# A change to a kernel

A Trainium2 kernel in raw Bass. Each change is traced through the code before it is run; then its result is given, and at the end why.

## The inputs

From the reference program:

~~~python
kernel_name = 'mk_conv_preact_d2_conv_nhwc64_r2_232b6f'
~~~

The reference program's inputs, by name, type and shape:

~~~text
x: float32 [8, 128, 128, 32]
L0_conv_w15: float32 [5, 5, 96, 32]
L0_conv_b15: float32 [32]
L0_conv_w25: float32 [5, 5, 32, 32]
L0_conv_b25: float32 [32]
L0_conv_w13: float32 [3, 3, 96, 32]
L0_conv_b13: float32 [32]
L0_conv_w23: float32 [3, 3, 32, 32]
L0_conv_b23: float32 [32]
L0_conv_w12: float32 [2, 2, 96, 32]
L0_conv_b12: float32 [32]
L0_conv_w22: float32 [2, 2, 32, 32]
L0_conv_b22: float32 [32]
L0_conv_wd1: float32 [3, 3, 32, 32]
L0_conv_bd1: float32 [32]
L0_conv_wd2: float32 [3, 3, 32, 32]
L0_conv_bd2: float32 [32]
L0_conv_wd3: float32 [3, 3, 32, 32]
L0_conv_bd3: float32 [32]
L0_conv_wca: float32 [1, 1, 32, 96]
L0_conv_bca: float32 [96]
L0_conv_wcb: float32 [3, 3, 128, 32]
L0_conv_bcb: float32 [32]
L0_conv_bn_gamma: float32 [32]
L0_conv_bn_beta: float32 [32]
L0_conv_bn_mean: float32 [32]
L0_conv_bn_var: float32 [32]
L0_conv_whf: float32 [1, 1, 96, 32]
L0_conv_bhf: float32 [32]
L1_conv_codebook: float32 [512, 32]
~~~

## The kernel

This version passes the check below. Parts that the changes do not touch are left out, as marked.

~~~python
import numpy as np
import concourse.bass as bass
from concourse import mybir
from concourse.alu_op_type import AluOpType as ALU
from contextlib import ExitStack
ACT = mybir.ActivationFunctionType
F32 = mybir.dt.float32
F32R = mybir.dt.float32r
U32 = mybir.dt.uint32
P = 128
IMAGES, HEIGHT, WIDTH, CH = 8, 128, 128, 32
CODES = 512
ROWS = HEIGHT // 2
COLS = WIDTH // 2
BLK = 4
JN = COLS // BLK
PAD = 2
RP = ROWS + 2 * PAD
HALF = JN // 2
MAP = JN * ROWS
XCHUNKS = 8
CW = WIDTH // XCHUNKS * CH
SIDE_LL = 3
TILES = WIDTH
JTILES = TILES // JN
CTILES = TILES // XCHUNKS
XTURN = 10
LEAD, REAR = 9, 16
BANKS = 4
PARTS = 3
STACKED = 16 * BLK
KST = PARTS * CH + 2
LEAK = 0.3
PRIMED = 1
GN_EPS, BN_EPS = 1e-5, 1e-3
LL, HL, LH, HH = range(4)
BANDS = (LH, HL, HH)
CONVS = {
    "w15": (3, (-2, -1, 0, 1, 2), (-2, -1, 0, 1, 2)),
    "w13": (3, (-1, 0, 1), (-1, 0, 1)),
    "w25": (1, (-2, -1, 0, 1, 2), (-2, -1, 0, 1, 2)),
    "w12": (3, (0, 1), (0, 1)),
    "w23": (1, (-1, 0, 1), (-1, 0, 1)),
    "w22": (1, (0, 1), (0, 1)),
    "wd1": (1, (-2, 0, 2), (-2, 0, 2)),
    "wd2": (1, (-2, 0, 2), (-2, 0, 2)),
    "wd3": (1, (-2, 0, 2), (-2, 0, 2)),
    "wca": (3, (0,), (0,)),
    "wcb": (4, (-1, 0, 1), (-1, 0, 1)),
    "whf": (3, (0,), (0,)),
}
OWN, EDGE, LEFT, RIGHT = range(4)
KINDS = {"w15": (OWN, EDGE), "w13": (OWN, LEFT, RIGHT), "w25": (OWN, EDGE), "w12": (OWN, RIGHT),
         "w23": (OWN, EDGE), "w22": (OWN, EDGE), "wd1": (OWN, EDGE), "wd2": (OWN, EDGE), "wd3": (OWN, EDGE),
         "wca": (OWN,), "wcb": (OWN, LEFT, RIGHT), "whf": (OWN,)}
PACKED = {"w23": ((-1, False), (0, True)), "w22": ((0, True),)}
def row_offsets(name, kind):
    if kind == EDGE and name in PACKED:
        return [off for off, _ in PACKED[name]]
    return CONVS[name][1]
def maps_of(name, kind):
    return range(CONVS[name][0] if kind in (OWN, EDGE) else 1)
def weight_slots():
    slots, first = {}, {}
    for name in CONVS:
        first[name] = len(slots)
        for kind in KINDS[name]:
            for m in maps_of(name, kind):
                for ky in range(len(row_offsets(name, kind))):
                    slots[name, m, kind, ky] = len(slots)
    first["end"] = len(slots)
    return slots, first
SLOTS, FIRST = weight_slots()
NW = FIRST["end"]
ORDER = ["w15", "w13", "w25", "w12", "w23", "w22", "wd1", "wd2", "wd3"]
GROUP = {}
for _n in ORDER:
    for _h in range(2):
        GROUP[_n, _h] = len(GROUP)
for _m in range(3):
    for _h in range(2):
        GROUP["wca", _m, _h] = len(GROUP)
for _n in ("whf", "wcb"):
    for _h in range(2):
        GROUP[_n, _h] = len(GROUP)
NG = len(GROUP)
RING = 4
assert NG % RING == 0
COL = {n: i for i, n in enumerate(["b15", "b13", "b12", "b25", "b23", "b22", "bd1", "bd2", "bd3", "bca0", "bca1",
                                   "bca2", "bcb", "bn_gamma", "bn_beta", "bn_mean", "bn_var", "bhf"])}
def bank_turns():
    turns = []
    for c in range(XCHUNKS):
        turns.append(("ychunk", c))
        for t in range(c * CTILES, (c + 1) * CTILES):
            if t % CTILES == XTURN:
                turns.append(("xchunk", c))
            if t == TILES - 4:
                turns.append(("mean1",))
            if t == TILES - 2:
                turns.append(("var1",))
            turns.append(("tile", t))
    return turns
TURNS = bank_turns()
BANK = {x: i % BANKS for i, x in enumerate(TURNS)}
RUN_ENDS = [x[1] for x, y in zip(TURNS, TURNS[1:] + [("end",)]) if x[0] == "tile" and y[0] not in ("tile", "ychunk")]
def make_plan():
    plan = []
    for n in ORDER:
        pairs = [(kind, half) for kind in KINDS[n] for half in range(2)]
        if n == "w22":
            pairs.sort(key=lambda x: x[1])
        for kind, half in pairs:
            for m in maps_of(n, kind):
                for ky in range(len(row_offsets(n, kind))):
                    plan.append(("mm", n, half, m, kind, ky))
    for m in range(3):
        for half in range(2):
            plan.append(("mm", "wca", half, m, OWN, 0))
    for m in range(4):
        if m == 3:
            plan += [("mm", "whf", half, 2, OWN, 0) for half in range(2)]
        for half in range(2):
            for ky in range(3):
                plan.append(("mm", "wcb", half, m, OWN, ky))
        if m in (1, 2):
            plan += [("mm", "whf", half, m - 1, OWN, 0) for half in range(2)]
        plan.append(("cbmap", m))
    for half in range(2):
        for kind in (LEFT, RIGHT):
            for ky in range(3):
                plan.append(("mm", "wcb", half, 0, kind, ky))
    at = {LEAD: [("mean2",)], LEAD + 6: [("var2",)], LEAD + 9: [("bias2",)], LEAD + 10: [("side",)]}
    places = [i for i in range(LEAD + 12, len(plan) - REAR)
              if not (plan[i][1] in ("w22", "wd1", "wd2", "wd3") and plan[i][4] != OWN and plan[i][2] == 1)]
    for k, x in enumerate(TURNS):
        at.setdefault(places[k * len(places) // len(TURNS)], []).append(x)
    out = []
    for i, x in enumerate(plan):
        out += at.get(i, [])
        out.append(x)
    return out
PLAN = make_plan()
MAKER = {"w25": "w15", "w23": "w13", "w22": "w12", "wd2": "wd1", "wd3": "wd2", "wca": "wd3"}
LEAKY = ORDER
HAS_EDGE = ["w15", "w13", "w12", "wd1", "wd2"]
def last_products():
    seen = {}
    for i, x in enumerate(PLAN):
        if x[0] == "mm":
            key = ("wca", x[3], x[2]) if x[1] == "wca" else (x[1], x[2])
            seen.setdefault(key, []).append(i)
    return {k: (v[0], v[-1]) for k, v in seen.items()}
SPAN = last_products()
MAP_DONE = [max(j for j in range(i) if PLAN[j][0] == "mm") for i, x in enumerate(PLAN) if x[0] == "cbmap"]
EDGES = ((slice(0, P // 2), slice(1, JN), slice(0, JN - 1)),
         (slice(P // 2, P), slice(0, JN - 1), slice(1, JN)))
SIDES = ((0, slice(P - CH, P), slice(0, JN - 1), slice(1, JN)),
         (1, slice(0, CH), slice(1, JN), slice(0, JN - 1)))
def wait(eng, sem, value):
    if not isinstance(value, int) or value > 0:
        eng.wait_ge(sem, value)
def wait_apart(eng, sem, value, passed):
    wait(eng, sem, value)
    eng.sem_inc(passed, 1)
def conv_vq_kernel(nc, x, weights, params, codes4, codebook, ident, group_mean, part_mask, out):
    ctx = ExitStack()
    with ctx:
        def sb(name, shape, dt=F32):
            return ctx.enter_context(nc.sbuf_tensor(name, shape, dt))
        def sem(name):
            return ctx.enter_context(nc.semaphore(name))
        w_sb = sb("w_sb", [P, NW, P])
        prm = sb("prm", [P, len(COL)])
        idn = sb("idn", [P, P])
        gmean = sb("gmean", [P, P])
# ... lines 177 to 189 left out
        brest = sd[:, :].rearrange("p s j e i -> p (s j e i)")
        bands = [sb(f"bands{i}", [P, 2, JN, 2, ROWS]) for i in range(2)]
        hf = [[sb(f"hf{m}{k}", [P, JN, RP]) for k in range(2)] for m in range(3)]
        lln = sb("lln", [P, JN, RP])
        side = [sb(f"side{k}", [P, JN, RP]) for k in range(2)]
        ha = [sb(f"ha{k}", [P, JN, RP]) for k in range(2)]
        hb = [sb(f"hb{k}", [P, JN, RP]) for k in range(2)]
        br = [sb(f"br{m}", [P, JN, ROWS]) for m in range(3)]
        z = sb("z", [P, 2, HALF, ROWS])
        hsum = sb("hsum", [P, JN, ROWS])
        ync = sb("ync", [P, 2, CW])
        vqc = sb("vqc", [P, 2, CW])
# ... lines 202 to 224 left out
        ring = [ctx.enter_context(nc.psum_tensor(f"ring{i}", [P, HALF, ROWS], F32)) for i in range(RING)]
        score = [ctx.enter_context(nc.psum_tensor(f"score{i}", [P, CODES], F32)) for i in range(4)]
# ... lines 227 to 245 left out
        s_hfw = sem("s_hfw")
# ... lines 247 to 251 left out
        s_phf = sem("s_phf")
        s_pside = sem("s_pside")
        s_cbmap = sem("s_cbmap")
        s_band = sem("s_band")
# ... lines 256 to 262 left out
        s_yl = sem("s_yl")
        s_ysth = sem("s_ysth")
# ... lines 265 to 267 left out
        s_yT = sem("s_yT")
# ... lines 269 to 279 left out
        LEAKY_TILE = {"w15": ha, "w13": hb, "w12": ha, "wd1": ha, "wd2": hb, "wd3": ha}
# ... lines 281 to 283 left out
        def rounds(eng, body):
            body(0, 0, True, False, True)
            for b in range(1, IMAGES - 1):
                body(b, b % 2, True, True, True)
            body(IMAGES - 1, 1, True, True, False)
            body(IMAGES, 0, False, True, False)
        def own(tile, half, rows=slice(PAD, PAD + ROWS)):
            return tile[:, half * HALF:(half + 1) * HALF, rows]
        def raw(par, slot):
            return bands[par][:, slot // 2, :, slot % 2, :]
        @block.sync
        def _(sp):
            def load(b, k):
                wait(sp, s_xord, XCHUNKS * b + k - 1)
                for e in range(2):
                    sp.dma_start(xnat[e * ROWS:(e + 1) * ROWS, k % 2, :],
                                 xv[b, e, :, k * CW:(k + 1) * CW] if isinstance(b, int) else
                                 xv[bass.ds(b, 1), e, :, k * CW:(k + 1) * CW].rearrange("b i n -> (b i) n")
                                 ).then_inc(s_x[k % 2], 16)
            def store(v, c):
                sp.wait_ge(s_add, PRIMED + XCHUNKS * v + c + 1)
                for e in range(2):
                    sp.dma_start(ov[v, e, :, c * CW:(c + 1) * CW] if isinstance(v, int) else
                                 ov[bass.ds(v, 1), e, :, c * CW:(c + 1) * CW].rearrange("b i n -> (b i) n"),
                                 vqc[e * ROWS:(e + 1) * ROWS, c % 2, :]).then_inc(s_store[c % 2], 16)
# ... lines 309 to 315 left out
            def stack(v, j):
                if j >= 2:
                    wait_apart(sp, s_tile, TILES * v + JTILES * (j - 1), s_passed[2])
                sp.wait_ge(s_yl, JN * v + j + 1)
                for g in range(BLK):
                    sp.dma_start(yst[CH:2 * CH, j % 2, g].bitcast(F32),
                                 yl[g * CH:(g + 1) * CH, j % 2].bitcast(F32)).then_inc(s_yst[j % 2], 16)
            def body(b, par, conv, quant, nxt):
                early = 4 if quant else XCHUNKS
                if nxt:
# ... lines 326 to 340 left out
        def _(pe):
            def transpose4(dst, src, last):
                for n in range(4):
                    t = nc.tensor.transpose(dst[:, n * P:(n + 1) * P], src(n), idn[:, :])
                t.then_inc(last, 1)
            def bank_free(v, turn, quant, nxt):
                u = TURNS.index(turn) - BANKS
                while u >= 0:
# ... lines 349 to 355 left out
                    if what == "tile" and quant:
                        pe.wait_ge(s_idx, TILES * v + k + 1)
                        return
                    if what in ("mean1", "var1") and nxt:
                        pe.wait_ge((s_dev if what == "mean1" else s_veps)[0], v + 3)
                        return
                    u -= BANKS
                if quant:
                    pe.wait_ge(s_parts, v + 1)
            def xchunk(b, k, bank):
                pe.wait_ge(s_xord, XCHUNKS * b + k + 1)
                transpose4(score[bank], lambda n: xord[:, k % 2, n * P:(n + 1) * P], s_xT)
            def combine(which, src, bank, ready, n, done):
                pe.wait_ge(ready, n + 1)
                nc.tensor.matmul(score[bank][:, 0:1], gmean[:, :], src, start=True, stop=True).then_inc(done, 1)
            def mean(which, n, bank):
                combine(which, mv[which][:, 0:1], bank, s_agg[which], n, s_mean[which])
            def var(which, n, bank):
                combine(which, vsum[which][:, :], bank, s_dev[which], n, s_var[which])
            def bias2(v):
                pe.wait_ge(s_neg, v + 1)
                pe.wait_ge(s_cbs, v + 1)
                nc.tensor.matmul(score[2][:, :], factors[:, :], cbs[:, :], start=True, stop=True)\
                    .then_inc(s_bias, 1)
            def yview(par, wp, j):
                return bands[par][:, wp, j].rearrange("p e i -> p (e i)")
            def ychunk(v, par, c):
                transpose4(score[BANK["ychunk", c]], lambda n: yview(par, n % 2, 2 * c + n // 2), s_yT)
            def tile(v, t):
                j = t // JTILES
                if t % JTILES == 0:
                    pe.wait_ge(s_ysth, 2 * (JN * v + j + 1))
                    pe.wait_ge(s_yst[j % 2], STACKED * ((JN // 2) * v + j // 2 + 1))
                wp, g = t % JTILES // BLK, t % BLK
                nc.tensor.matmul(score[BANK["tile", t]][:, :], yst[0:KST, j % 2, g, wp], cst[0:KST, :],
                                 start=True, stop=True).then_inc(s_tile, 1)
            def source(n, m, kind):
                if kind in (LEFT, RIGHT):
                    return side[kind - LEFT]
                if n == "wcb" and m == 0:
                    return lln
                if n == "wcb":
                    return hf[m - 1][0]
                if n in ("w15", "w13", "w12", "whf"):
                    return hf[m][kind]
                return {"w25": ha, "w23": hb, "w22": ha, "wd1": hb, "wd2": ha, "wd3": hb, "wca": ha}[n][kind]
            def inputs_ready(b, n, half, m, kind):
                if n == "w15" and half == 0:
                    pe.wait_ge(s_hfw, 6 * b + (m + 1 if kind == 0 else m + 4))
                elif n == "w13" and kind == LEFT and half == 0:
                    pe.wait_ge(s_side, b + 1)
                elif n in MAKER and m == 0:
                    if kind == 0:
                        pe.wait_ge(s_leaky, len(LEAKY) * 2 * b + GROUP[MAKER[n], half] + 1)
                    elif half == 0:
                        pe.wait_ge(s_edge, len(HAS_EDGE) * b + HAS_EDGE.index(MAKER[n]) + 1)
                elif n == "wd1":
                    if kind == 0:
# ... lines 414 to 416 left out
                elif n == "wcb":
                    if kind != OWN:
                        if kind == LEFT and half == 0:
                            pe.wait_ge(s_pside, b + 1)
                    elif m == 0:
                        if half == 0:
# ... lines 423 to 427 left out
            def product(i, b, n, half, m, kind, ky, seen):
# ... lines 429 to 431 left out
                if i == first:
                    wait(pe, s_free, NG * b + g - (RING - 1))
                if (n, half, m, kind) not in seen:
                    seen.add((n, half, m, kind))
# ... lines 436 to 445 left out
                elif i in MAP_DONE:
                    t.then_inc(s_cbmap, 1)
            def body(b, par, conv, quant, nxt):
                seen, v = set(), b - 1
                for i, step in enumerate(PLAN):
# ... lines 451 to 453 left out
                    elif quant and what == "mean2":
                        wait(pe, s_veps[0], b + 1 if conv else b)
                        wait(pe, s_idx, TILES * v)
                        mean(1, v, 0)
                    elif quant and what == "var2":
# ... lines 459 to 470 left out
                    elif nxt and what == "mean1":
                        bank_free(v, step, quant, nxt)
                        mean(0, b + 1, BANK[step])
                    elif nxt and what == "var1":
                        bank_free(v, step, quant, nxt)
                        var(0, b + 1, BANK[step])
            pe.wait_ge(s_ident, 16)
            for k in range(XCHUNKS):
                if k >= BANKS:
                    pe.wait_ge(s_xev, k - BANKS + 1)
                xchunk(0, k, k % BANKS)
            pe.wait_ge(s_const, 16 * 4)
            pe.wait_ge(s_init, 1)
# ... lines 484 to 487 left out
        def _(act):
            def load_weights(names):
                for n in names:
                    hi = min([f for f in FIRST.values() if f > FIRST[n]])
                    act.dma_start(w_sb[:, FIRST[n]:hi, :], weights[:, FIRST[n]:hi, :]).then_inc(s_w[n], 16)
            def col(name):
                return prm[:, COL[name]:COL[name] + 1]
            def edge_copy(tiles):
                for p, src, dst in EDGES:
                    t = nc.scalar.copy(tiles[1][p, dst, PAD:PAD + ROWS], tiles[0][p, src, PAD:PAD + ROWS])
                return t
            def packed_copy(tiles, both):
                near = (0, 3) if both else (0,)
                for group in near:
                    src, dst = EDGES[group // 2][1:]
                    for shift in range(2):
                        to = abs(group - shift)
                        t = nc.scalar.copy(tiles[1][to * CH:(to + 1) * CH, dst, PAD:PAD + ROWS],
                                           tiles[0][group * CH:(group + 1) * CH, src,
                                                    PAD + shift:PAD + shift + ROWS])
                return t
            def evacuate(b, key):
                g = GROUP[key]
                n, half = key[0], key[-1]
                bank = ring[g % RING]
                act.wait_ge(s_grp, NG * b + g + 1)
                if n in LEAKY:
                    wait(act, s_leaky, len(LEAKY) * 2 * b + g - 1)
                    nc.scalar.activation(z[:, g % 2], bank[:, :, :], ACT.Identity, bias=col("b" + n[1:]))\
                        .then_inc(s_free, 1)
                    if half == 1 and n in HAS_EDGE:
                        act.wait_ge(s_leaky, len(LEAKY) * 2 * b + g + 1)
                        fill = packed_copy(LEAKY_TILE[n], n == "w13") if n in ("w13", "w12") else \
                            edge_copy(LEAKY_TILE[n])
                        fill.then_inc(s_edge, 1)
                    if half == 1 and n == "w22":
                        act.wait_ge(s_sum, 2 * b + 2)
                        edge_copy(hb).then_inc(s_yedge, 1)
                elif n == "wca":
                    m = key[1]
                    nc.scalar.activation(br[m][:, half * HALF:(half + 1) * HALF, :], bank[:, :, :],
                                         ACT.Sigmoid, bias=col(f"bca{m}")).then_inc(s_free, 1)
                elif n == "whf":
                    t = nc.scalar.activation(br[2][:, half * HALF:(half + 1) * HALF, :], bank[:, :, :],
                                             ACT.Identity, bias=bhfh[:, :], scale=0.5)
                    t.then_inc(s_free, 1)
                else:
                    nc.scalar.activation(br[0][:, half * HALF:(half + 1) * HALF, :], bank[:, :, :],
                                         ACT.Identity, bias=bnbh[:, :], scale=bnsh[:, :])
# ... lines 537 to 539 left out
            def block_of(par, j, rows=slice(0, P)):
                return bands[par][rows, :, j].rearrange("p w e i -> p w (e i)")
            def high(v, par, j):
                act.wait_ge(s_band, v + 1)
                if j >= 2:
                    act.wait_ge(s_yl, JN * v + j - 1)
                nc.scalar.copy(yh[:, j % 2], block_of(par, j)).then_inc(s_yh, 1)
            def stack_high(v, par, j, part):
                if j >= 2:
                    act.wait_ge(s_tile, TILES * v + JTILES * (j - 1))
                for g in range(BLK):
                    t = nc.scalar.copy(yst[part * CH:(part + 1) * CH, j % 2, g],
                                       block_of(par, j, slice(g * CH, (g + 1) * CH)))
                t.then_inc(s_ysth, 1)
            def weighted_sides(b):
                for k in range(3):
                    act.wait_ge(s_phf, 6 * b + 2 * k + 2)
                    for to, near, src, dst in SIDES:
                        t = nc.scalar.copy(side[to][k * CH:(k + 1) * CH, dst, PAD:PAD + ROWS],
                                           hf[k][0][near, src, PAD:PAD + ROWS])
                t.then_inc(s_pside, 1)
            def xorder(b, k):
                act.wait_ge(s_x[k % 2], 32 * ((XCHUNKS // 2) * b + k // 2 + 1))
                wait(act, s_xT, XCHUNKS * b + k - 1)
                src = xnat[:, k % 2, :].rearrange("p (j g w c) -> p w j g c", g=4, w=2, c=CH)
                dst = xord[:, k % 2, :].rearrange("p (w j g c) -> p w j g c", w=2, g=4, c=CH)
                for w in range(2):
                    t = nc.scalar.copy(dst[:, w], src[:, w])
                t.then_inc(s_xord, 1)
            def xcopy(b, k, bank):
                act.wait_ge(s_xT, XCHUNKS * b + k + 1)
                wait(act, s_dwt, XCHUNKS * b + k - 1)
                nc.scalar.copy(xt[:, k % 2].rearrange("p w j e i -> p (w j e i)"), score[bank][:, :])\
                    .then_inc(s_xev, 1)
                if k + 2 < XCHUNKS:
                    xorder(b, k + 2)
            def ycopy(v, c):
                act.wait_ge(s_yT, XCHUNKS * v + c + 1)
                act.wait_ge(s_add, PRIMED + XCHUNKS * v + max(c - 1, 0))
                dst = ync[:, c % 2, :].rearrange("p (j g w c) -> p j w g c", g=4, w=2, c=CH)
                src = score[BANK["ychunk", c]][:, :].rearrange("p (j w g c) -> p j w g c", g=4, w=2, c=CH)
                for j in range(2):
                    t = nc.scalar.copy(dst[:, j], src[:, j])
                t.then_inc(s_yev, 1)
            def normal_ll(n, par):
                wait(act, s_cbmap, 4 * (n - 1) + 1)
                nc.scalar.activation(lln[:, :, PAD:PAD + ROWS], raw(par, LL), ACT.Identity, bias=shift1[:, :],
                                     scale=scale1[:, :]).then_inc(s_lln, 1)
            def normal_own(n, par, m):
                act.wait_ge(s_norm, n + 1)
                wait(act, s_cbmap, 4 * (n - 1) + m + 2)
                nc.scalar.activation(hf[m][0][:, :, PAD:PAD + ROWS], raw(par, BANDS[m]), ACT.Identity,
                                     bias=0.0, scale=scale1[:, :]).then_inc(s_hfw, 1)
            def normal_side(n, par):
                for to, near, src, dst in SIDES:
                    for q in range(4):
                        band = raw(par, LL if q == SIDE_LL else BANDS[q])
                        t = nc.scalar.activation(side[to][q * CH:(q + 1) * CH, dst, PAD:PAD + ROWS],
                                                 band[near, src], ACT.Identity,
                                                 bias=shift1[near, :] if q == SIDE_LL else 0.0,
                                                 scale=scale1[near, :])
                t.then_inc(s_side, 1)
            def normal_edge(n, par, m):
                for p, s, d in EDGES:
                    t = nc.scalar.activation(hf[m][1][p, d, PAD:PAD + ROWS], raw(par, BANDS[m])[p, s],
                                             ACT.Identity, bias=0.0, scale=scale1[p, :])
                t.then_inc(s_hfw, 1)
            def body(b, par, conv, quant, nxt):
                v = b - 1
                for i, step in enumerate(PLAN):
                    what = step[0]
                    if nxt and i == 0:
                        for k in range(2):
                            xorder(b + 1, k)
                    if quant and what == "mean2":
                        for j in range(2):
                            high(v, 1 - par, j)
                        for part in (0, 2):
                            stack_high(v, 1 - par, 0, part)
                    elif quant and what == "tile":
                        j, k = step[1] // JTILES, step[1] % JTILES
                        if k in (1, 3) and j + 1 < JN:
                            stack_high(v, 1 - par, j + 1, k - 1)
                        if k == JTILES // 2 and j + 2 < JN:
                            high(v, 1 - par, j + 2)
                    elif quant and what == "ychunk":
                        ycopy(v, step[1])
                    elif nxt and what == "xchunk":
                        xcopy(b + 1, step[1], BANK[step])
                    elif nxt and what == "cbmap" and step[1] == 3:
                        for m in range(3):
                            normal_own(b + 1, 1 - par, m)
# ... lines 632 to 634 left out
                    elif conv and what == "cbmap" and step[1] == 1:
                        weighted_sides(b)
                    elif conv and what == "mm":
                        for key, (_, last) in SPAN.items():
                            if last == i:
                                evacuate(b, key)
                if nxt:
                    for m in range(3):
                        normal_edge(b + 1, 1 - par, m)
            for k in range(2):
                xorder(0, k)
            for k in range(XCHUNKS):
                xcopy(0, k, k % BANKS)
                if k == 4:
                    load_weights(ORDER[:1])
            load_weights([n for n in CONVS if n != ORDER[0]])
            act.wait_ge(s_zero, 1)
            for m in range(3):
                normal_own(0, 0, m)
            normal_ll(0, 0)
            act.wait_ge(s_bn, 1)
            for m in range(3):
                normal_edge(0, 0, m)
            rounds(act, body)
        @block.vector
        def _(dve):
            def after(ins, sem, value):
                ins.then_inc(sem, 1)
                dve.wait_ge(sem, value)
            def statistics(which, n, sem, base, bank, variances):
                dve.wait_ge(s_mean[which], n + 1)
                after(nc.vector.tensor_copy(mall[which][:, :], score[bank][:, 0:1]), sem, base + 1)
                after(nc.vector.tensor_tensor(dev[which][:, :], mv[which][:, 0:1], mall[which][:, :],
                                              ALU.subtract), sem, base + 2)
                nc.vector.scalar_tensor_tensor(out=vsum[which][:, :], in0=dev[which][:, :],
                                               scalar=dev[which][:, :], in1=variances, op0=ALU.mult,
                                               op1=ALU.add).then_inc(s_dev[which], 1)
            def variance(which, n, bank):
                dve.wait_ge(s_var[which], n + 1)
                nc.vector.tensor_scalar_add(veps[which][:, :], score[bank][:, 0:1], GN_EPS).then_inc(s_veps[which], 1)
                dve.wait_ge(s_rstd[which], n + 1)
            NSTEP = 2 * XCHUNKS + 5
            def xchunk(n, par, k):
                base = NSTEP * n + 2 * k
                dve.wait_ge(s_xev, XCHUNKS * n + k + 1)
                slot = xt[:, k % 2]
                nc.vector.bn_stats(st1[:, k, :], slot.rearrange("p w j e i -> p (w j e i)"))
                wait(dve, s_dwt, XCHUNKS * n + k)
                nc.vector.tensor_tensor(sd[:, 0], slot[:, 0], slot[:, 1], ALU.add).then_inc(s_dn, 1)
                nc.vector.tensor_tensor(sd[:, 1], slot[:, 1], slot[:, 0], ALU.subtract).then_inc(s_dn, 1)
                dve.wait_ge(s_dn, base + 2)
                js = slice(2 * k, 2 * k + 2)
                pair = sd[:, :].rearrange("p s j e i -> p e j s i")
                nc.vector.tensor_tensor(bands[par][:, 0, js], pair[:, 0], pair[:, 1], ALU.add)
                nc.vector.tensor_tensor(bands[par][:, 1, js], pair[:, 1], pair[:, 0], ALU.subtract)\
                    .then_inc(s_dwt, 1)
            def aggregate1(n):
                wait_apart(dve, s_dwt, XCHUNKS * (n + 1), s_passed[0])
                nc.vector.bn_aggr(mv[0][:, :], st1[:, :, :]).then_inc(s_agg[0], 1)
            def mean1(n, bank):
                statistics(0, n, s_dn, NSTEP * n + 2 * XCHUNKS, bank, mv[0][:, 1:2])
            def var1(n, par, bank):
                variance(0, n, bank)
                wait(dve, s_side, n)
                nc.vector.tensor_scalar_mul(scale1[:, :], rstd[0][:, :], 0.5).then_inc(s_dn, 1)
                nc.vector.tensor_scalar(resid[par][:, :], rstd[0][:, :], 0.25, 0.25, ALU.mult, ALU.add)\
                    .then_inc(s_dn, 1)
                nc.vector.tensor_scalar(nresid[par][:, :], rstd[0][:, :], -0.25, -0.25, ALU.mult, ALU.add)\
                    .then_inc(s_dn, 1)
                dve.wait_ge(s_dn, NSTEP * (n + 1))
                nc.vector.tensor_scalar(shift1[:, :], mall[0][:, :], rstd[0][:, :], -2.0, ALU.mult, ALU.mult)\
                    .then_inc(s_norm, 1)
            def leaky(b, n, half):
                g = GROUP[n, half]
                js = slice(half * HALF, (half + 1) * HALF)
                dst = own(LEAKY_TILE[n][0], half) if n in LEAKY_TILE else br[("w25", "w23", "w22").index(n)][:, js, :]
                dve.wait_ge(s_free, NG * b + g + 1)
                nc.vector.scalar_tensor_tensor(out=dst, in0=z[:, g % 2], scalar=LEAK, in1=z[:, g % 2],
                                               op0=ALU.mult, op1=ALU.max).then_inc(s_leaky, 1)
            def branch_pair(b, half):
                js = slice(half * HALF, (half + 1) * HALF)
                dve.wait_ge(s_leaky, len(LEAKY) * 2 * b + GROUP["w23", half] + 1)
                nc.vector.tensor_tensor(br[0][:, js, :], br[0][:, js, :], br[1][:, js, :], ALU.add)\
                    .then_inc(s_dc, 1)
            def branch_sum(b, half):
                js = slice(half * HALF, (half + 1) * HALF)
                dve.wait_ge(s_leaky, len(LEAKY) * 2 * b + GROUP["w22", half] + 1)
                dve.wait_ge(s_dc, 2 * b + half + 1)
                nc.vector.tensor_tensor(own(hb[0], half), br[0][:, js, :], br[2][:, js, :], ALU.add)\
                    .then_inc(s_sum, 1)
            ESTEP, LSTEP, QSTEP = 6, 4, 2 + 2 + 1 + 3
            def upper_bands(b, par):
                base = ESTEP * b
                dve.wait_ge(s_side, b + 1)
                after(nc.vector.tensor_tensor(hsum[:, :, :], raw(par, HL), raw(par, HH), ALU.add), s_de, base + 1)
                after(nc.vector.tensor_tensor(raw(par, HH), raw(par, HL), raw(par, HH), ALU.subtract),
# ... lines 731 to 735 left out
                t.then_inc(s_de, 1)
                wait_apart(dve, s_de, base + 3, s_passed[0])
                after(nc.vector.bn_aggr(mvh[:, :], sth[:, :, :]), s_de, base + 4)
                after(nc.vector.scalar_tensor_tensor(out=hsq[:, :], in0=mvh[:, 0:1], scalar=mvh[:, 0:1],
                                                     in1=mvh[:, 1:2], op0=ALU.mult, op1=ALU.add), s_de, base + 5)
                nc.vector.tensor_scalar(hvar[:, :], hsq[:, :], resid[par][:, :], resid[par][:, :],
                                        ALU.mult, ALU.mult).then_inc(s_de, 1)
                dve.wait_ge(s_free, NG * b + GROUP["whf", 1] + 1)
                nc.vector.scalar_tensor_tensor(out=raw(par, LH), in0=raw(par, LH), scalar=0.25, in1=br[2][:, :, :],
                                               op0=ALU.mult, op1=ALU.add)
            def lower_bands(b, par, half):
                js = slice(half * HALF, (half + 1) * HALF)
                base = LSTEP * (2 * b + half)
                low, high = raw(par, LL)[:, js], raw(par, LH)[:, js]
                dve.wait_ge(s_free, NG * b + GROUP["wcb", half] + 1)
                after(nc.vector.tensor_tensor(br[0][:, js, :], br[0][:, js, :], br[1][:, js, :], ALU.mult),
                      s_dl, base + 1)
# ... lines 753 to 758 left out
            def finish(v, par):
                base = QSTEP * v
                wait_apart(dve, s_dl, LSTEP * 2 * (v + 1), s_passed[0])
                nc.vector.bn_aggr(mv[1][:, :], st2[:, :, :]).then_inc(s_agg[1], 1)
                for out_lh, res in ((raw(par, LL), nresid), (raw(par, LH), resid)):
                    t = nc.vector.scalar_tensor_tensor(out=out_lh, in0=raw(par, HH), scalar=res[par][:, :],
                                                       in1=raw(par, HL), op0=ALU.mult, op1=ALU.add)
                after(t, s_dq, base + 1)
                dve.wait_ge(s_agg[1], v + 1)
                after(nc.vector.tensor_tensor(vpart[:, :], mv[1][:, 1:2], hvar[:, :], ALU.add), s_dq, base + 2)
            def finish_rest(par):
                for out_h, res in ((raw(par, HL), nresid), (raw(par, HH), resid)):
                    t = nc.vector.scalar_tensor_tensor(out=out_h, in0=hsum[:, :, :], scalar=res[par][:, :],
                                                       in1=z[:, :].rearrange("p h j i -> p (h j) i"),
                                                       op0=ALU.mult, op1=ALU.add)
                t.then_inc(s_band, 1)
            def var2(v):
                variance(1, v, 1)
                base = QSTEP * v + 4
                after(nc.vector.tensor_scalar_mul(scale2[:, :], rstd[1][:, :], 2.0), s_dq, base + 1)
                nc.vector.tensor_scalar(factors[0:CH, :], idn[0:CH, :], 0.0, mall[1][0:CH, :],
                                        ALU.mult, ALU.subtract).then_inc(s_neg, 1)
                nc.vector.tensor_scalar(cbs[0:3 * CH, :], cb4[0:3 * CH, :], scale2[0:3 * CH, :], None, ALU.mult)\
                    .then_inc(s_cbs, 1)
            def bias2(v):
                base = QSTEP * v + 5
                hh, lo, bb = slice(0, 2 * CH), slice(2 * CH, 3 * CH), slice(3 * CH, KST)
                dve.wait_ge(s_cbs, v + 1)
                nc.vector.tensor_copy(cst[hh, :], cbs[hh, :])
                after(nc.vector.tensor_copy(chigh[lo, :], cbs[lo, :]), s_dq, base + 1)
                nc.vector.tensor_tensor(cst[lo, :], cbs[lo, :], chigh[lo, :], ALU.subtract)
                dve.wait_ge(s_bias, v + 1)
                after(nc.vector.tensor_copy(chigh[bb, :], score[2][bb, :]), s_dq, base + 2)
                after(nc.vector.scalar_tensor_tensor(out=brest[bb, :], in0=chigh[bb, :], scalar=pmask[bb, 0:1],
                                                     in1=score[2][bb, :], op0=ALU.mult, op1=ALU.add),
                      s_dq, base + 3)
                nc.vector.tensor_copy(cst[bb, :], brest[bb, :]).then_inc(s_parts, 1)
            def maximum(v, t):
                if t % CTILES == 0:
                    c = t // CTILES
                    dve.wait_ge(s_add, PRIMED + XCHUNKS * v + max(c - 1, 0))
                wait_apart(dve, s_tile, TILES * v + t + 1, s_passed[0])
                nc.vector.max(top8[:, t % 4, :], score[BANK["tile", t]][:, :]).then_inc(s_top, 1)
            def index(v, t):
                wait_apart(dve, s_top, TILES * v + t + 1, s_passed[0])
                nc.vector.max_index(idx[:, t // CTILES % 2, t % CTILES, :], top8[:, t % 4, :],
                                    score[BANK["tile", t]][:, :]).then_inc(s_idx, 1)
            def body(b, par, conv, quant, nxt):
                v = b - 1
                pending = None
                if quant:
                    finish(v, 1 - par)
                for i, step in enumerate(PLAN):
                    what = step[0]
                    if quant and what == "mean2":
                        statistics(1, v, s_dq, QSTEP * v + 2, 0, vpart[:, :])
                        finish_rest(1 - par)
                    elif quant and what == "var2":
                        var2(v)
                    elif quant and what == "bias2":
                        bias2(v)
                    elif quant and what == "tile":
                        t = step[1]
                        maximum(v, t)
                        if pending is not None:
                            index(v, pending)
                        pending = t
                        if t in RUN_ENDS:
                            index(v, t)
                            pending = None
                    elif nxt and what == "xchunk":
                        xchunk(b + 1, 1 - par, step[1])
                        if step[1] == XCHUNKS - 1:
                            aggregate1(b + 1)
                    elif nxt and what == "mean1":
                        mean1(b + 1, BANK[step])
                    elif nxt and what == "var1":
                        var1(b + 1, 1 - par, BANK[step])
                    elif conv and what == "cbmap" and step[1] == 3:
                        upper_bands(b, par)
                    elif conv and what == "mm" and step[1] == "wcb" and SPAN["wcb", step[2]][1] == i:
                        lower_bands(b, par, step[2])
                    elif conv and what == "mm":
                        n, half = step[1], step[2]
                        if n in LEAKY and SPAN[n, half][1] == i:
                            leaky(b, n, half)
                            if n == "w23":
                                branch_pair(b, half)
                            if n == "w22":
                                branch_sum(b, half)
            squares = slice(3 * CH, P)
            nc.vector.memset(factors[0:3 * CH, :], 0.0)
            nc.vector.memset(yst[3 * CH:KST].bitcast(F32).rearrange("p s g w n -> p (s g w n)"), 1.0)
            nc.vector.memset(factors[squares, :], -1.0).then_inc(s_init, 1)
            for k in range(XCHUNKS):
                xchunk(0, 0, k)
            aggregate1(0)
            mean1(0, 0)
            var1(0, 0, 1)
            dve.wait_ge(s_const, 16 * 4)
            after(nc.vector.tensor_tensor(cbs[squares, :], cb4[squares, :], cb4[squares, :], ALU.mult), s_d0, 1)
            def col(name):
                return prm[:, COL[name]:COL[name] + 1]
            nc.vector.tensor_scalar_add(bnv[:, :], col("bn_var"), BN_EPS).then_inc(s_bnv, 1)
            dve.wait_ge(s_bnr, 1)
            after(nc.vector.tensor_tensor(bns[:, :], bnr[:, :], col("bn_gamma"), ALU.mult), s_d0, 2)
            after(nc.vector.tensor_tensor(bnt[:, :], col("bcb"), col("bn_mean"), ALU.subtract), s_d0, 3)
# ... lines 866 to 869 left out
            nc.vector.tensor_scalar_mul(bhfh[:, :], col("bhf"), 0.5).then_inc(s_bn, 1)
            rounds(dve, body)
        @block.gpsimd
        def _(pool):
            def rsqrt(dst, src, done):
                nc.gpsimd.tensor_tensor(dst[:, :], src[:, :], power[:, :], ALU.pow).then_inc(done, 1)
            def norm(which, n):
                pool.wait_ge(s_veps[which], n + 1)
                rsqrt(rstd[which], veps[which], s_rstd[which])
            def gather(v, t):
                c, k = t // CTILES, t % CTILES
                if k == 0:
                    pool.wait_ge(s_store[c % 2], PRIMED + 32 * ((XCHUNKS // 2) * v + c // 2))
                wait_apart(pool, s_idx, TILES * v + t + 1, s_passed[1])
                w = 8 * (k // JTILES) + 2 * (k % BLK) + k % JTILES // BLK
                nc.gpsimd.indirect_dma_start(
                    vqc[:, c % 2, w * CH:(w + 1) * CH], None, codebook[:, :],
                    bass.IndirectOffsetOnAxis(idx[:, c % 2, k, 0:1], 0)).then_inc(s_gather[c % 2], 16)
            def low(v, par, j):
                pool.wait_ge(s_yh, JN * v + j + 1)
                if j >= 2:
                    pool.wait_ge(s_yst[j % 2], STACKED * ((JN // 2) * v + j // 2))
                nc.gpsimd.tensor_tensor(yl[:, j % 2], bands[par][:, :, j].rearrange("p w e i -> p w (e i)"),
                                        yh[:, j % 2], ALU.subtract).then_inc(s_yl, 1)
            def add(v, c):
                pool.wait_ge(s_yev, XCHUNKS * v + c + 1)
                pool.wait_ge(s_gather[c % 2], 256 * ((XCHUNKS // 2) * v + c // 2 + 1))
                nc.gpsimd.tensor_tensor(vqc[:, c % 2, :], vqc[:, c % 2, :], ync[:, c % 2, :], ALU.add)\
                    .then_inc(s_add, 1)
            def attend(b, m):
                for half in range(2):
                    js = slice(half * HALF, (half + 1) * HALF)
                    pool.wait_ge(s_free, NG * b + GROUP["wca", m, half] + 1)
                    nc.gpsimd.tensor_tensor(own(hf[m][0], half), own(hf[m][0], half), br[m][:, js, :], ALU.mult)\
                        .then_inc(s_phf, 1)
            def body(b, par, conv, quant, nxt):
                v = b - 1
                for i, step in enumerate(PLAN):
                    what = step[0]
                    if quant and what == "mean2":
                        for j in range(2):
                            low(v, 1 - par, j)
                    elif quant and what == "var2":
                        norm(1, v)
                    elif quant and what == "tile":
                        t = step[1]
                        if t % JTILES == JTILES // 2 and t // JTILES + 2 < JN:
                            low(v, 1 - par, t // JTILES + 2)
                        gather(v, t)
                        if t % CTILES == 5 and t > CTILES:
                            add(v, t // CTILES - 1)
                    elif nxt and what == "var1":
                        norm(0, b + 1)
                    elif conv and what == "mm":
                        for m in range(3):
                            if SPAN["wca", m, 1][1] == i:
# ... lines 926 to 941 left out
def block_matrices(w, name):
    rows, cols = CONVS[name][1:]
    n = FIRST[name]
    out = np.zeros((BLK, CH, len([k for k in SLOTS if k[0] == name]), BLK, CH), w.dtype)
    for (conv, m, kind, ky), slot in SLOTS.items():
        if conv != name:
            continue
# ... lines 949 to 974 left out
def kernel(**inputs):
# ... lines 976 to 981 left out
    a.update(bca0=bca[0], bca1=bca[1], bca2=bca[2])
    params = np.stack([np.tile(a[n], BLK) for n in COL], axis=1)
# ... lines 984 to 986 left out
    arrays = {
# ... lines 988 to 990 left out
        "codes4": np.ascontiguousarray(np.tile(code.T, (BLK, 1))),
        "codebook": code,
        "ident": np.eye(P, dtype=f32),
        "group_mean": np.tile(np.eye(CH, dtype=f32), (BLK, BLK)) / f32(BLK),
# ... lines 995 to 997 left out
    args = [nc.dram_tensor(f"in_{n}", arrays[n].shape, F32, kind="ExternalInput").ap() for n in names]
    out = nc.dram_tensor("out", (IMAGES, HEIGHT, WIDTH, CH), F32, kind="ExternalOutput").ap()
# ... lines 1000 to 1003 left out
~~~

## The check

Each version is built for the chip and then run in the instruction-level simulator with its race detector on. The run must end, and the outputs must be finite and agree with the reference within bounds. A version can fail by a data race, a semaphore race, a deadlock, NaN or inf, wrong values, a read of memory that it has not written, or a refusal by the build. The simulator fills memory that was never written with NaN and refuses most reads of bytes that still belong to an earlier tile.

## Change 1, to the kernel above

~~~diff
--- before.py
+++ after.py
@@ -24,8 +24,10 @@
 TILES = WIDTH
 JTILES = TILES // JN
 CTILES = TILES // XCHUNKS
-XTURN = 10
-LEAD, REAR = 9, 16
+XTURN = 3
+LEAD, REAR = 9, 12
+SHORT, LONG = 0.4, 1.4
+CHAIN = ("w22", "wd1", "wd2", "wd3")
 BANKS = 4
 PARTS = 3
 STACKED = 16 * BLK
@@ -95,15 +97,50 @@
         for t in range(c * CTILES, (c + 1) * CTILES):
             if t % CTILES == XTURN:
                 turns.append(("xchunk", c))
-            if t == TILES - 4:
+            if t == TILES - 8:
                 turns.append(("mean1",))
-            if t == TILES - 2:
+            if t == TILES - 6:
                 turns.append(("var1",))
             turns.append(("tile", t))
     return turns
 TURNS = bank_turns()
 BANK = {x: i % BANKS for i, x in enumerate(TURNS)}
-RUN_ENDS = [x[1] for x, y in zip(TURNS, TURNS[1:] + [("end",)]) if x[0] == "tile" and y[0] not in ("tile", "ychunk")]
+XDELAY = 3
+HAAR_AT = {min(c * CTILES + XTURN + XDELAY - 1, TILES - 1): c for c in range(XCHUNKS)}
+RUN_ENDS = [x[1] for x, y in zip(TURNS, TURNS[1:] + [("end",)])
+            if x[0] == "tile" and (x[1] in HAAR_AT or y[0] in ("mean1", "var1", "end"))]
+PRODUCT = 0.87
+SCORE = 0.235
+ARGMAX = 1.265
+HAAR = 2.1
+PASS = 0.61
+EVACUATE = 0.85
+def spread_turns(plan, at):
+    ends = {}
+    for i, x in enumerate(plan):
+        if x[0] == "mm" and x[1] in ORDER:
+            ends[x[1], x[2]] = i
+    work = {i: (2 if key[0] in ("w23", "w22") else 1) for key, i in ends.items()}
+    near = {j for (n, _), i in ends.items() if n in CHAIN for j in range(i - 1, i + 2)}
+    turns = list(TURNS)
+    pe = dve = 0.0
+    for i in range(LEAD + 12, len(plan) - REAR):
+        while turns and (dve <= pe + (SHORT if i in near else LONG)):
+            what = turns[0][0]
+            turn = turns.pop(0)
+            at.setdefault(i, []).append(turn)
+            pe += SCORE if what == "tile" else 2 * SCORE
+            if what == "tile":
+                dve = max(dve, pe + 0.4) + ARGMAX
+                if turn[1] in HAAR_AT:
+                    at[i].append(("haar", HAAR_AT[turn[1]]))
+                    dve += HAAR
+        if plan[i][0] == "mm":
+            pe += PRODUCT
+        if i in work:
+            dve = max(dve, pe + EVACUATE) + work[i] * PASS
+    while turns:
+        at.setdefault(len(plan) - REAR - 1, []).append(turns.pop(0))
 def make_plan():
     plan = []
     for n in ORDER:
@@ -131,10 +168,7 @@
             for ky in range(3):
                 plan.append(("mm", "wcb", half, 0, kind, ky))
     at = {LEAD: [("mean2",)], LEAD + 6: [("var2",)], LEAD + 9: [("bias2",)], LEAD + 10: [("side",)]}
-    places = [i for i in range(LEAD + 12, len(plan) - REAR)
-              if not (plan[i][1] in ("w22", "wd1", "wd2", "wd3") and plan[i][4] != OWN and plan[i][2] == 1)]
-    for k, x in enumerate(TURNS):
-        at.setdefault(places[k * len(places) // len(TURNS)], []).append(x)
+    spread_turns(plan, at)
     out = []
     for i, x in enumerate(plan):
         out += at.get(i, [])
@@ -680,6 +714,10 @@
                 slot = xt[:, k % 2]
                 nc.vector.bn_stats(st1[:, k, :], slot.rearrange("p w j e i -> p (w j e i)"))
                 wait(dve, s_dwt, XCHUNKS * n + k)
+                if n >= 2:
+                    dve.wait_ge(s_yT, XCHUNKS * (n - 2) + k + 1)
+                    dve.wait_ge(s_yl, JN * (n - 2) + 2 * k + 2)
+                    dve.wait_ge(s_ysth, 2 * (JN * (n - 2) + 2 * k + 2))
                 nc.vector.tensor_tensor(sd[:, 0], slot[:, 0], slot[:, 1], ALU.add).then_inc(s_dn, 1)
                 nc.vector.tensor_tensor(sd[:, 1], slot[:, 1], slot[:, 0], ALU.subtract).then_inc(s_dn, 1)
                 dve.wait_ge(s_dn, base + 2)
@@ -826,7 +864,7 @@
                         if t in RUN_ENDS:
                             index(v, t)
                             pending = None
-                    elif nxt and what == "xchunk":
+                    elif nxt and what == "haar":
                         xchunk(b + 1, 1 - par, step[1])
                         if step[1] == XCHUNKS - 1:
                             aggregate1(b + 1)
~~~

### Trace

1. The diff, hunk by hunk.
 - Constants: `XTURN` 10 to 3, `REAR` 16 to 12; `SHORT`, `LONG`, `CHAIN` added.
 - `bank_turns`: `mean1` moves to before tile 120, `var1` to before tile 122. `BANK` follows, so score banks change.
 - `HAAR_AT`, `RUN_ENDS`: a new `("haar", c)` step after tile 16c+5; runs end there and before `mean1`, `var1` and the end.
 - `spread_turns`: places turns in `PLAN` by a cost estimate, replacing `places`.
 - Vector `xchunk`: three waits, on `s_yT`, `s_yl`, `s_ysth`, for n >= 2.
 - Vector `body`: `xchunk` and `aggregate1` run at "haar".

2. Is every haar placed? The last loop, `while turns: at.setdefault(...)`, appends no haar, so tile 117 must be placed in the main loop. The plan has 178 branch products, 6 `wca`, 24 + 12 `wcb`, 6 `whf` and 4 cbmaps, 230 entries. The range is 21 to 217, with 193 products. Final `pe` is about 193*0.87 + 128*0.235 + 18*0.47 = 206. `dve` needs 128*1.265 + 8*2.1 + 22*0.61 = 192, plus perhaps 9 of idle near the `CHAIN` ends. Ten tiles follow tile 117, so its haar lands near 188, about 20 below the limit of `pe + LONG`. A small remainder could hold only late tiles, without a haar. All eight are placed.

3. Order of turns. Turns are popped in sequence at rising i, and leftovers go to index 217, in front of cbmap 3. `normal_own(b + 1, ...)` on ScalarE at cbmap 3 waits `s_norm`, whose `var1` is earlier in every engine's walk. `bias2` is at index 18, before index 21. `SPAN` and `MAP_DONE` pick out "mm" entries, so the extra "haar" entries do not change which products they name.

4. Banks. A chunk has 18 turns: `ychunk` at 18c, tiles at 18c+1..3, `xchunk` at 18c+4, then the other tiles. So `xchunk` uses banks 0, 2, 0, 2. `mean1` is turn 136 (bank 0) and `var1` turn 139 (bank 3). In body 0 no tiles run, and the first `xchunk` writes `score[0]`, which the prologue's mean used. Could VectorE still be reading it? The prologue's `var` waits `s_dev[0]`, incremented after the copy to `mall`, and PE issues that before body 0. The read of bank 1 is no longer met by an `xchunk`.

5. Banks across bodies. `mean2` writes bank 0 and waits `s_veps[0] >= b+1`, so VectorE has read both the mean (bank 0) and variance (bank 3) of image b. It also waits `s_idx >= 128v`. Tile 122 (turn 140, bank 0) follows `mean1` and waits `s_dev[0] >= v+3`; image n = v+2 supplies count n+1. The part of `bank_free` for xchunk and ychunk is left out. It walks `TURNS` by name, so the new positions reach it.

6. Pending indices. Without a run end before `xchunk`, tile 16c+2 stays pending until tile 16c+3. Does PE need it sooner? PE's `xchunk` follows `ychunk` in the same bank, tile 16c+3 follows tile 16c, and tile 16c+5 follows tile 16c+2, indexed after the maximum of 16c+3. At tile 117 the order is maximum, index 116, index 117, haar 7, `aggregate1`, then tiles 118 and 119, then `mean1`. Tile 119 is a run end. Tile 121 is too: GpSimd must gather through tile 121 before `norm`, while `var1` on VectorE waits `s_rstd`. `index(v, 121)` precedes it, so that cycle does not form.

7. Haar's overwrite of `bands[1 - par]`. Image n = b+1 reuses the buffer of v = n-2. At tile 16k+5 the walk is in block 2k, so tile waits no longer imply that block 2k+1 was stacked. The writes go to `js = slice(2 * k, 2 * k + 2)`. Readers of image v after `finish_rest` are:
 - PE `ychunk(v, k)`: blocks 2k, 2k+1; `s_yT >= 8v+k+1` covers it.
 - GpSimd `low` of block 2k+1: `s_yl >= 16v+2k+2`; it runs at tile 16k-4, or at mean2 for k=0.
 - ScalarE `high`: `low` waits `s_yh`, so it comes earlier.
 - ScalarE `stack_high`: two increments a block, `s_ysth >= 2(16v+2k+2)`.
 For k=0, v=0 the values are 1, 2, 4; for k=3, v=0 they are 4, 8, 16; for k=7 they are 8, 16, 32. Each matches the last reader exactly, and each semaphore has one incrementing engine. Bodies are Python-unrolled, so `if n >= 2` compares integers. Images 0 and 1 are the first users of their buffers.

8. Do those waits close a cycle? `stack_high` of block 2k+1 is at tiles 16k+1 and 16k+3, with `s_tile >= 128v+16k`; both precede tile 16k+5. ScalarE reaches `xcopy` before part 2, and that needs PE's earlier `xchunk` and `s_dwt >= 8n+k-1`, meaning haar k-2 complete. GpSimd's preceding gathers need indices up to 16k-5, already issued by VectorE. Every dependency seen points earlier in the plan.

9. Scratch. `brest` aliases `sd`, but `bias2` reads it on VectorE before any haar, and haar k waits `s_dwt` for haar k-1. `xt` slot k%2 is refilled only after haar k-2. `s_dn` per image is still 16 + 2 + 3 = 21. `shift1` and `scale1` are rewritten only after `s_side >= n`, by which time `normal_side` of image b is finished.

10. SyncE loads. `xcopy(k)` calls `xorder(k + 2)`, needing load k+2 at tile 16k+3 instead of 16k+10. The SyncE body's interleaving of loads, stores and stacks is left out. Four loads are early, so load 4 is first needed at tile 35; a store of chunk 0 completes around tile 21, and stack 5 needs tile 31. For load 4, a deadlock would require it to stand behind work that needs a tile between 35 and 42; nothing printed shows that.

11. Forecast. The riskiest access is haar's early overwrite of `bands`, closed by the three exact waits of step 7. Remaining doubt lies in the unseen SyncE order. A pass is expected.

Verdict before the run: it passes the check (chance of passing: 80 in 100).

### Result

The version failed with a data race.

~~~text
RaceCondition: Single-core race (core 0)
WRITE(hf00) without proper synchronization with prior op READ(hf00) which is Activation instruction #117, but this WRITE is only synchronized with Activation instructions through #116.
Prior Instruction I-6994 : ACT TensorCopy wait:S[s_phf]>=2 out=[dt.float32@side0_set+70:[[1088, 32], [68, 15], [1, 64]]] in=[dt.float32@hf00_set+104450:[[1088, 32], [68, 15], [1, 64]]] 
Current Instruction I-7008 : ACT Activation wait:S[s_cbmap]>=2 out=[dt.float32@hf00_set+2:[[1088, 128], [68, 16], [1, 64]]] in=[dt.float32@bands1_set+2048:[[4096, 128], [128, 16], [1, 64]], 0, dt.float32@scale1_set:[[1, 128], [1, 1]], 0] func=ActivationFunctionType.Identity  update:S[s_hfw]++1
~~~

## Trying a fix

The message sets the write of `hf[0][0]` by `normal_own(1, ...)`, waiting `s_cbmap` >= 2, against the first `weighted_sides(0)` copy, ScalarE #117, which reads it; ScalarE is known finished only through #116. `s_cbmap` counts TensorE products. The other wait, `s_norm`, reaches back through `s_agg` and `s_dwt` to the `s_xev` of `xcopy` 7. With `XTURN` 10 that copy fell near index 202, after `cbmap` 1 at 199, so `s_norm` covered the side copies by accident. `XTURN = 3` and `spread_turns` put it ahead of them. A repair needs an explicit completion wait or an explicit drain: `s_pside` rises once per image, on the last of the six copies. Placed in `normal_own`, it covers all three maps and leaves the new schedule alone.

~~~diff
--- before.py
+++ after.py
@@ -622,4 +622,5 @@
             def normal_own(n, par, m):
                 act.wait_ge(s_norm, n + 1)
+                wait(act, s_pside, n)
                 wait(act, s_cbmap, 4 * (n - 1) + m + 2)
                 nc.scalar.activation(hf[m][0][:, :, PAD:PAD + ROWS], raw(par, BANDS[m]), ACT.Identity,
~~~

For image n the count n is reached by `weighted_sides(n - 1)`, earlier in ScalarE's own order, so the wait closes all six reads and cannot form a cycle through later work. The helper skips n = 0 in the prologue, and the next increment follows the wait in program order. The fault showed in body 0, so the remaining doubt is in later bodies, chiefly the left-out SyncE order of loads and stores. A pass is the likelier outcome. Chance of passing: 77 in 100.

The patched version passed the check.

The run confirms that the missing wait was the fault, and no other check failed; the patched version was not run on a chip. The patch cures: it keeps the new schedule and adds an order that no other wait gave. It gives up starting `normal_own` before the side copies have completed. One wait on `s_pside` in front of the `for m in range(3)` loop at `cbmap` 3 would serve as well.

## Why change 1 failed

The rule comes from the message: issue order on ScalarE is not accepted, so a wait or an explicit drain must cover the earlier read. Before the change `s_norm` did so by position: `xchunk` 7 was turn 137, and 137*183//146 = 171 gives `places[171]`, which is plan entry 202, after the side copies at entry 199. Harm on a chip was not run and is unclear; the Trainium skill calls ScalarE strict FIFO.

The trace in hindsight. No step visited `normal_own`'s overwrite of `hf[m][0]`. Step 3 quoted "`normal_own(b + 1, ...)` on ScalarE at cbmap 3 waits `s_norm`" only to check deadlock and did not ask whether the data ordering survived the move. Step 9 then went through scratch buffers without `hf`. For `brest` it relied on `bias2` coming before any haar on VectorE, which is the kind of issue order that the message does not accept; an order there can come from PE's `s_parts` wait in `bank_free` and the `s_tile` waits that follow it. Step 7 looked for reads once implied by position, but only for `bands`.

The printed code showed the gap. PE's printed wait on `s_pside` is for the LEFT products, which come after `cbmap` 3, so that wait supplies no order in time.

Step 2's own estimate, haar 7 at about 188 in the cost units of `spread_turns` (not a plan entry), puts `xcopy` 7 near 182 in the same units, one haar and three tiles earlier. By entry 199 `pe` has reached about 189, so that copy lies before `weighted_sides`. Step 11 named the `bands` overwrite as riskiest; the patched version passed with its three waits unchanged. The doubt that step 11 left was only in the SyncE order, and its forecast of a pass was wrong.

To carry over. When a change moves a step earlier in a shared plan, list the semaphore chains that start at it and check which earlier reads and writes, such as the reads of `hf` here, were covered only because that step came after them.
